# A change to a kernel

A Trainium2 kernel in raw Bass. Each change is traced through the code before it is run; then its result is given, and at the end why.

## The inputs

From the reference program:

~~~python
kernel_name = 'mk_hybrid_d1_jaxref_r4_1fb269'
~~~

The reference program's inputs, by name, type and shape:

~~~text
L0_attn_a_x: float32 [2, 2048, 256]
L0_attn_a_WQ: float32 [256, 256]
L0_attn_a_bQ: float32 [256]
L0_attn_a_WK: float32 [256, 256]
L0_attn_a_bK: float32 [256]
L0_attn_a_WV: float32 [256, 256]
L0_attn_a_bV: float32 [256]
L0_attn_a_WO: float32 [256, 256]
L0_attn_a_bO: float32 [256]
L0_attn_a_WQr: float32 [16, 16]
L0_attn_a_WKr: float32 [16, 16]
L0_attn_b_A_log: float32 [256, 16]
L0_attn_b_D_param: float32 [256]
L0_attn_b_W_bc: float32 [256, 32]
L0_attn_b_W_dt: float32 [256, 64]
L0_attn_b_W_dtproj: float32 [64, 256]
L0_attn_b_b_dtproj: float32 [256]
L0_ffn_router_w: float32 [64, 256]
L0_ffn_w_gate: float32 [64, 256, 192]
L0_ffn_w_up: float32 [64, 256, 192]
L0_ffn_w_down: float32 [64, 192, 256]
L0_ffn_ws_gate_up: float32 [256, 384]
L0_ffn_ws_down: float32 [192, 256]
~~~

## The kernel

This version passes the check below. Parts that the changes do not touch are left out, as marked.

~~~python
from contextlib import ExitStack
import numpy as np
import concourse.bass as bass
from concourse import mybir
F32 = mybir.dt.float32
BF16 = mybir.dt.bfloat16
I32 = mybir.dt.int32
U32 = mybir.dt.uint32
ALU = mybir.AluOpType
ACT = mybir.ActivationFunctionType
AX = mybir.AxisListType
P = 128
BATCH, SEQ, D = 2, 2048, 256
TOK = BATCH * SEQ
TILES = TOK // P
DC = D // P
HEADS, DK = 16, 16
GT = 4
GROUP = GT * P
GROUPS = TOK // GROUP
KT = SEQ // P
QC = SEQ // GROUP
LN_EPS = 1e-5
BANK = 512
EXPERTS, TOP, CAP, FF = 64, 8, 128, 192
FC, FP = 2, 96
# ... lines 27 to 29 left out
Q_PARTS = (0, 1, 0, 1, 2, 0)
K_PARTS = (0, 0, 1, 1, 0, 2)
MAX_PARTS = 4
MAX_ROWS = DK * MAX_PARTS
# ... lines 34 to 42 left out
    def sb(self, name, shape, dt=F32):
        return self.ctx.enter_context(self.nc.sbuf_tensor(f"{self.tag}_{name}", shape, dt))
    def ps(self, name, shape, dt=F32):
        return self.ctx.enter_context(self.nc.psum_tensor(f"{self.tag}_{name}", shape, dt))
    def sem(self, name):
        self.sems.append(self.nc.alloc_semaphore(f"{self.tag}_{name}"))
        return self.sems[-1]
# ... lines 50 to 53 left out
class Chain:
    def __init__(self, eng, sem, start=0):
        self.eng, self.sem, self.start, self.n = eng, sem, start, 0
    def __call__(self, ins):
        self.n += 1
        return ins.then_inc(self.sem, 1)
    def settle(self):
        self.eng.wait_ge(self.sem, v(self.start + self.n))
class Step:
    def __init__(self, eng, turn, a=1, b=0, held=None):
        self.eng, self.turn, self.a, self.b = eng, turn, a, b
# ... lines 65 to 76 left out
def v(x):
    return x.value() if isinstance(x, Step) else x
def early(n, k):
    return isinstance(n, int) and n < k
def turns(eng, body, count, ring, first, last):
    assert (last - first) % ring == 0 and first >= 1
    for n in range(first):
        body(n, n % ring, n // ring, count - 1 - n)
    with eng.Fori(0, (last - first) // ring) as i:
        at = Step(eng, i)
        for n in range(first, first + ring):
            body(at * ring + n, n % ring, at + n // ring, count - last)
    for n in range(last, count):
        body(n, n % ring, n // ring, count - 1 - n)
def tile_of(x_sb, t):
    return x_sb[:, bass.ds(t, 1), :].rearrange("p a d -> p (a d)")
# ... lines 93 to 98 left out
def layer_norm_stats(dve, own, rows, stats, mom, var_ready):
    for j, x in enumerate(rows):
        own(dve.bn_stats(stats[:, j, :], x))
    own.settle()
    own(dve.tensor_tensor(mom[:, 0, :], stats[:, :, 1], stats[:, :, 4], ALU.add))
    own(dve.tensor_tensor(mom[:, 1, :], stats[:, :, 1], stats[:, :, 4], ALU.subtract))
    own(dve.tensor_tensor(mom[:, 2, :], stats[:, :, 2], stats[:, :, 5], ALU.add))
    own.settle()
    own(dve.tensor_tensor(mom[:, 3, :], mom[:, 1, :], mom[:, 1, :], ALU.mult))
    own(dve.tensor_scalar(mom[:, 4, :], mom[:, 0, :], 0.5, None, ALU.mult))
    own(dve.tensor_scalar(mom[:, 2, :], mom[:, 2, :], 1.0 / D, LN_EPS, ALU.mult, ALU.add))
    own.settle()
    dve.scalar_tensor_tensor(out=mom[:, 5, :], in0=mom[:, 3, :], scalar=0.25, in1=mom[:, 2, :],
                             op0=ALU.mult, op1=ALU.add).then_inc(var_ready, 1)
# ... lines 113 to 121 left out
        bcol = {s: m.sb(f"bcol{s}", [P, DC]) for s in "qk"}
        bf = m.sb("bf", [P, 2, DC])
        bv = m.sb("bv", [P, D])
        stats = m.sb("stats", [P, GT, 6])
        mom = m.sb("mom", [P, 6, GT])
        mhalf = m.sb("mhalf", [P, GT])
        rstd = m.sb("rstd", [P, GT])
        xn = m.sb("xn", [P, GT, D])
        xnT = m.sb("xnT", [P, 2, DC, GROUP])
        full = m.sb("full", [P, 2, GROUP])
        rest = m.sb("rest", [P, 2, GROUP])
        parts = m.sb("parts", [P, 2, 4, 3, GROUP], BF16)
        pT = m.ps("pT", [P, DC, BANK])
        pQK = m.ps("pQK", [P, 4, BANK])
        pV = m.ps("pV", [P, 2, BANK])
        w_in = {s: m.sem(f"w_in{s}") for s in "qkv"}
        b_in = m.sem("b_in")
        x_in = [m.sem(f"x_in{n}") for n in range(4)]
        consts = m.sem("consts")
# ... lines 141 to 145 left out
        dve_own = m.sem("dve_own")
        var_ready = m.sem("var_ready")
        rstd_ready = m.sem("rstd_ready")
        xn_ready = m.sem("xn_ready")
        turned = m.sem("turned")
        xnT_ready = m.sem("xnT_ready")
# ... lines 152 to 164 left out
        FIRST, LAST = 2, GROUPS - 2
# ... lines 166 to 176 left out
            def group(n, s, turn, ahead):
                b, col = v(n) // QC, (v(n) % QC) * GROUP
                for j in range(4):
                    sp.wait_ge(parts_ready, v(n * 4 + (j + 1)))
                    side, c2 = (q_dram, k_dram)[j // 2], j % 2
                    dst = side.rearrange("a (b r) n -> r a b n", b=BATCH)
                    sp.dma_start(dst[c2 * P:(c2 + 1) * P, :, bass.ds(b, 1), bass.ds(col, GROUP)]
                                 .rearrange("r a b n -> r a (b n)"), parts[:, s, j, :, :]).then_inc(stored[s], 16)
# ... lines 185 to 196 left out
            def group(n, s, turn, ahead):
                if ahead:
                    rstd_of(n + 1)
                for j in range(4):
                    pool.wait_ge(part1_ready, v(n * 4 + (j + 1)))
                    pool.tensor_tensor(parts[:, s, j, 2, :], rest[:, j % 2, :], parts[:, s, j, 1, :],
                                       ALU.subtract).then_inc(parts_ready, 1)
# ... lines 204 to 216 left out
            def copy_xnT(n, s):
                act.wait_ge(turned, v(n + 1))
                if not early(n, 2):
                    act.wait_ge(v_done, v(n * 2 - 2))
                act.activation(xnT[:, s, :, :], pT[:, :, :], ACT.Copy).then_inc(xnT_ready, 1)
            def group(n, s, turn, ahead):
                for j in range(4):
                    act.wait_ge(qk_done, v(n * 4 + (j + 1)))
                    if j >= 2 or not early(n, 1):
                        act.wait_ge(rest_ready, v(n * 4 + (j - 1)))
                    act.activation(full[:, j % 2, :], pQK[:, j, :], ACT.Identity,
                                   bias=bf[:, j // 2, j % 2:j % 2 + 1]).then_inc(full_ready, 1)
                    if not early(n, 2):
                        act.wait_ge(stored[s], v(turn * 64))
                    act.activation(parts[:, s, j, 0, :], pQK[:, j, :], ACT.Identity,
                                   bias=bf[:, j // 2, j % 2:j % 2 + 1]).then_inc(part0_ready, 1)
                if ahead:
                    copy_xnT(n + 1, (s + 1) % 2)
# ... lines 235 to 248 left out
            def norm(n):
                own = Chain(dve, dve_own, n * OWN_LN)
                rows = [tile_of(x_sb, v(n * GT) + j) for j in range(GT)]
                if early(n, 1):
                    dve.wait_ge(x_in[0], 16)
                elif isinstance(n, int) and n == 2:
                    for c in range(1, 4):
                        dve.wait_ge(x_in[c], 16)
                layer_norm_stats(dve, own, rows, stats, mom, var_ready)
                assert own.n == OWN_LN
                dve.wait_ge(rstd_ready, v(n + 1))
                if not early(n, 1):
                    dve.wait_ge(turned, v(n))
                for j in range(GT):
                    dve.tensor_scalar(xn[:, j, :], rows[j], mom[:, 4, j:j + 1], rstd[:, j:j + 1],
                                      ALU.subtract, ALU.mult).then_inc(xn_ready, 1)
# ... lines 265 to 315 left out
            def turn_group(n):
                pe.wait_ge(xn_ready, v(n * GT + GT))
                if not early(n, 1):
                    pe.wait_ge(xnT_ready, v(n))
                for c in range(DC):
                    for j in range(GT):
                        t = pe.transpose(pT[:, c, j * P:(j + 1) * P], xn[:, j, c * P:(c + 1) * P], ident[:, :])
                t.then_inc(turned, 1)
# ... lines 324 to 350 left out
def phase_attention(nc, io, x_sb, v_sb, num_dram, den_dram, inv_dram, q_dram, k_dram, sums, table):
    SLOTS = 3
    NH = BATCH * HEADS
# ... lines 354 to 363 left out
    FIRST, LAST = 1, NH - 4
# ... lines 365 to 390 left out
        consts = m.sem("consts")
# ... lines 392 to 707 left out
        w_in = m.sem("w_in")
# ... lines 709 to 717 left out
        def cols(g):
            return slice(g * GROUP, (g + 1) * GROUP)
# ... lines 720 to 781 left out
def phase_route(nc, io, tag, x_sb, ident, table, order, xnT_all):
    G = 4
    N = TILES // G
    HT = TILES // 2
    with ExitStack() as ctx:
# ... lines 787 to 791 left out
        stats = m.sb("stats", [P, G, 6])
        mom = m.sb("mom", [P, 6, G])
        mhalf = m.sb("mhalf", [P, G])
        rstd = m.sb("rstd", [P, G])
        rows = m.sb("rows", [P, 2, G, ROW])
        xnT = m.sb("xnT", [P, DC, GROUP])
# ... lines 798 to 808 left out
        pT = m.ps("pT", [P, DC, BANK])
        pL = m.ps("pL", [P, 2, BANK])
        pV = m.ps("pV", [P, BANK])
        VT = pV[:, 0:2 * P]
        w_in = m.sem("w_in")
        consts = m.sem("consts")
# ... lines 815 to 817 left out
        dve_own = m.sem("dve_own")
        var_ready = m.sem("var_ready")
        rstd_ready = m.sem("rstd_ready")
        xn_ready = m.sem("xn_ready")
        turned = m.sem("turned")
        xnT_ready = m.sem("xnT_ready")
# ... lines 824 to 831 left out
        kept = m.sem("kept")
        stored = [m.sem(f"stored{s}") for s in range(2)]
        block = ctx.enter_context(nc.Block())
        FIRST, LAST = 2, N - 2
        @block.sync
        def _(sp):
            sp.dma_start(rw[:, :], io["router_w"]).then_inc(w_in, 16)
            dst = table[0:TOK, :].rearrange("(h t p) c -> p h t c", p=P, h=2)
            def group(n, s, turn, ahead):
                sp.wait_ge(weights, v(n + 1))
                for h in range(2):
                    sp.dma_start(dst[:, h, bass.ds(v(n * 2), 2), :], rows[:, s, 2 * h:2 * h + 2, :])\
                      .then_inc(stored[s], 16)
# ... lines 845 to 848 left out
        def _(pool):
            pool.memset(mhalf[:, :], -0.5).then_inc(consts, 1)
            pool.iota(ranki[:, :], [[-P, TILES]], base=TOK, channel_multiplier=-1).then_inc(consts, 1)
            def group(n, s, turn, ahead):
                pool.wait_ge(var_ready, v(n + 1))
                pool.tensor_tensor(rstd[:, :], mom[:, 5, :], mhalf[:, :], ALU.pow).then_inc(rstd_ready, 1)
            turns(pool, group, N, 2, FIRST, LAST)
        @block.scalar
        def _(act):
            def copy_xnT(n):
                act.wait_ge(turned, v(n + 1))
                if not early(n, 1):
                    act.wait_ge(logits, v(n))
                act.activation(xnT[:, :, :], pT[:, :, :], ACT.Copy).then_inc(xnT_ready, 1)
                act.activation(xnT_all[:, :, bass.ds(v(n * GROUP), GROUP)], pT[:, :, :], ACT.Copy).then_inc(kept, 1)
            def group(n, s, turn, ahead):
                if ahead:
                    copy_xnT(n + 1)
                act.wait_ge(lg_less, v(n + 1))
                if not early(n, 1):
                    act.wait_ge(weights, v(n))
                act.activation(ex[:, :, :], less[:, :, :], ACT.Exp).then_inc(exp_ready, 1)
# ... lines 871 to 874 left out
        def _(dve):
# ... lines 876 to 880 left out
            def moments(n):
                own = Chain(dve, dve_own, n * OWN_LN)
                layer_norm_stats(dve, own, [tile_of(x_sb, v(n * 2) + HT * (q // 2) + q % 2) for q in range(G)],
                                 stats, mom, var_ready)
            def norm(n, s, turn):
                dve.wait_ge(rstd_ready, v(n + 1))
                if not early(n, 2):
                    dve.wait_ge(stored[s], v(turn * 32))
                for q in range(G):
                    dve.tensor_scalar(rows[:, s, q, 0:D], tile_of(x_sb, v(n * 2) + HT * (q // 2) + q % 2),
                                      mom[:, 4, q:q + 1], rstd[:, q:q + 1],
                                      ALU.subtract, ALU.mult).then_inc(xn_ready, 1)
            OWN_LN = 10
            route_own = m.sem("route_own")
            OWN_ROUTE = 1 + 4 + 4 + 1 + 3
            def group(n, s, turn, ahead):
# ... lines 897 to 949 left out
        def _(pe):
            pe.wait_ge(w_in, 16)
            for c in range(DC):
                mm = pe.transpose(pT[:, c, 0:EXPERTS], rw[:, c * P:(c + 1) * P], ident[0:EXPERTS, 0:EXPERTS])
            mm.then_inc(rw_turned, 1)
            pe.wait_ge(rwT_ready, 1)
            def turn_group(n, s):
                pe.wait_ge(xn_ready, v(n * 4 + 4))
                if not early(n, 1):
                    pe.wait_ge(kept, v(n))
                for c in range(DC):
                    for q in range(G):
                        mm = pe.transpose(pT[:, c, q * P:(q + 1) * P], rows[:, s, q, c * P:(c + 1) * P], ident[:, :])
                mm.then_inc(turned, 1)
            def logits_of(n, s):
# ... lines 965 to 967 left out
                for q in range(G):
                    for c in range(DC):
                        mm = pe.matmul(pL[:, s, q * EXPERTS:(q + 1) * EXPERTS], xnT[:, c, q * P:(q + 1) * P],
                                       rwT[:, c, :], start=(c == 0), stop=(c == DC - 1))
                mm.then_inc(logits, 1)
            def group(n, s, turn, ahead):
                if ahead:
                    turn_group(n + 1, (s + 1) % 2)
                    logits_of(n + 1, (s + 1) % 2)
                pe.wait_ge(val_ready, v(n + 1))
                if not early(n, 1):
                    pe.wait_ge(val_out, v(n))
                for j in range(2):
                    mm = pe.transpose(VT[:, j * P:(j + 1) * P], val[:, j, :, :].rearrange("p h e -> p (h e)"),
                                      ident[:, :])
                mm.then_inc(val_turned, 1)
# ... lines 984 to 986 left out
def phase_experts(nc, io, tag, x_sb, ident, order, xnT_all, table, sums):
    R = 6
    WR = 10
    LEAD = 4
    H, BLOCKS = FF // 3, 3
    G = 4
    N = TILES // G
    HT = TILES // 2
    with ExitStack() as ctx:
# ... lines 996 to 1033 left out
        w_in = [m.sem(f"w_in{s}") for s in range(WR)]
        consts = m.sem("consts")
        padded = m.sem("padded")
        x_in = [m.sem(f"x_in{s}") for s in range(R)]
        turned = m.sem("turned")
# ... lines 1039 to 1063 left out
        def _(pool):
# ... lines 1065 to 1094 left out
            for n in range(EXPERTS):
# ... lines 1096 to 1100 left out
                pool.indirect_dma_start(out=sums[n % 2][:, :],
                                        out_offset=bass.IndirectOffsetOnAxis(ap=ids[:, n:n + 1], axis=0),
                                        in_=y[n % R][:, :], in_offset=None, compute_op=ALU.add)\
# ... lines 1104 to 1108 left out
        def _(act):
            def shared_y(n, h):
# ... lines 1111 to 1113 left out
                act.activation(s_y[:, h, :], pY[:, h, :], ACT.Copy).then_inc(s_y_ready, 1)
            def shared(n, s, turn, ahead):
                for f in range(2 * FC):
# ... lines 1117 to 1119 left out
                    act.activation(s_gu[:, s, f, :], s_bank[f], ACT.Silu if f < FC else ACT.Copy).then_inc(s_out, 1)
                    if f % 2 and not early(n, 1):
                        shared_y(n - 1, f // 2)
            turns(act, shared, N, 2, 2, N - 2)
            for h in range(2):
                shared_y(N - 1, h)
            def copy_x(n):
                act.wait_ge(turned, n + 1)
                if n >= 2:
                    act.wait_ge(gated, n - 1)
                act.activation(xT[:, n % 2, :], pX[:, n % 2, 0:DC * P], ACT.Copy).then_inc(xT_ready, 1)
# ... lines 1131 to 1140 left out
        def _(dve):
            own = Chain(dve, ids_own)
            def largest(out, src):
                for k in range(CAP // TOP):
                    own(dve.max(out[:, k * TOP:(k + 1) * TOP], src))
                    own.settle()
                    if k < CAP // TOP - 1:
                        own(dve.match_replace(src, out[:, k * TOP:(k + 1) * TOP], src, 0.0))
                        own.settle()
# ... lines 1150 to 1154 left out
            dve.wait_ge(consts, 1)
# ... lines 1156 to 1158 left out
            own(dve.tensor_scalar(found[:, :], pI[:, 0:EXPERTS], -1.0, float(TOK), ALU.mult, ALU.add))
            own(dve.tensor_scalar(empty[:, :], pI[:, 0:EXPERTS], 0.0, slotf[:, 0:1], ALU.is_equal, ALU.mult))
            own.settle()
            dve.tensor_tensor(ids[:, :], found[:, :], empty[:, :], ALU.add).then_inc(ids_ready, 1)
            def weigh(n):
# ... lines 1164 to 1166 left out
                dve.tensor_scalar(y[n % R][:, :], pY[:, n % 2, 0:D], xg[n % R][:, D + n:D + n + 1], None,
                                  ALU.mult).then_inc(y_ready, 1)
            dve.wait_ge(padded, 2)
            for n in range(EXPERTS):
# ... lines 1171 to 1174 left out
                dve.tensor_tensor(hh[0:H, q, :, :].rearrange("p c n -> p (c n)"), sg[H:P, q, 0:2 * CAP],
                                  pG[H:P, q, CAP:3 * CAP], ALU.mult).then_inc(hh_ready, 1)
                dve.tensor_tensor(hh[H:P, q, 0, :], sg[0:H, q, 2 * CAP:3 * CAP], pG[0:H, q, 2 * CAP:3 * CAP],
                                  ALU.mult).then_inc(hh_ready, 1)
# ... lines 1179 to 1182 left out
        def _(pe):
            pe.wait_ge(s_w_in, 32)
            def shared_down(n, s, h):
# ... lines 1186 to 1188 left out
                for q in range(2):
                    for c in range(FC):
                        at = (2 * h + q) * P
                        mm = pe.matmul(pY[:, h, q * D:(q + 1) * D], s_hh[:, s, c, at:at + P], s_wd[:, c, :],
                                       start=(c == 0), stop=(c == FC - 1))
                mm.then_inc(s_down, 1)
            def shared(n, s, turn, ahead):
                for f in range(2 * FC):
                    if not early(n, 1):
                        pe.wait_ge(s_out, v(n * 4 + (f - 3)))
                    for c in range(DC):
                        mm = pe.matmul(s_bank[f], s_wgu[:, c, f * FP:(f + 1) * FP],
                                       xnT_all[:, c, bass.ds(v(n * GROUP), GROUP)],
                                       start=(c == 0), stop=(c == DC - 1))
                    mm.then_inc(s_gated, 1)
                    if f % 2 and not early(n, 1):
                        shared_down(n - 1, (s + 1) % 2, f // 2)
            turns(pe, shared, N, 2, 2, N - 2)
# ... lines 1207 to 1209 left out
            pe.transpose(pI[:, 0:EXPERTS], slots[:, :], ident[0:EXPERTS, 0:EXPERTS]).then_inc(ids_turned, 1)
            pe.wait_ge(s_out, 4 * N)
            pe.wait_ge(s_y_ready, 2 * N)
            def turn_x(n):
# ... lines 1214 to 1216 left out
                cols = xg[n % R][:, 0:D].rearrange("t (p c) -> t c p", c=DC)
                for c in range(DC):
                    mm = pe.transpose(pX[:, n % 2, c * P:(c + 1) * P], cols[:, c, :], ident[:, :])
                mm.then_inc(turned, 1)
            def down_product(n):
# ... lines 1222 to 1224 left out
                for c in range(2):
                    mm = pe.matmul(pY[:, n % 2, 0:D], hh[:, n % 2, c, :], wd[:, n % WR, c, :],
                                   start=(c == 0), stop=(c == 1))
                mm.then_inc(down, 1)
            turn_x(0)
            pe.wait_ge(padded, 2)
            for n in range(EXPERTS):
# ... lines 1232 to 1235 left out
                pe.wait_ge(w_in[w], 64 * (n // WR + 1))
                if n >= 2:
                    pe.wait_ge(hh_ready, 2 * (n - 1))
                for k in range(BLOCKS):
                    for c in range(DC):
                        mm = pe.matmul(pG[:, q, k * CAP:(k + 1) * CAP], wgu[:, w, c, k * P:(k + 1) * P], xT[:, q, c * P:(c + 1) * P],
                                       start=(c == 0), stop=(c == DC - 1))
                mm.then_inc(gated, 1)
# ... lines 1244 to 1246 left out
def phase_merge(nc, tag, x_sb, sums, out):
    with ExitStack() as ctx:
        m = Mem(nc, ctx, tag)
        part = m.sb("part", [P, GROUPS, 2, GT, D])
# ... lines 1251 to 1254 left out
        def group_of(a, n):
            return a[:, n * GT:(n + 1) * GT, :]
# ... lines 1257 to 1260 left out
        def _(sp):
# ... lines 1262 to 1264 left out
            for n in range(GROUPS):
                sp.wait_ge(added, 2 * n + 2)
                sp.dma_start(group_of(dst, n), group_of(x_sb, n)).then_inc(stored, 16)
            sp.wait_ge(stored, 16 * GROUPS)
        @block.scalar
        def _(act):
            for n in range(GROUPS):
                load(act, n, 1)
        @block.vector
        def _(dve):
            for n in range(GROUPS):
                row = group_of(x_sb, n)
                for q in range(2):
                    dve.wait_ge(s_in[q][n], 16)
                    if q:
                        dve.wait_ge(added, 2 * n + 1)
                    dve.tensor_tensor(row, row, part[:, n, q, :, :], ALU.add).then_inc(added, 1)
            dve.wait_ge(added, 2 * GROUPS)
def ffn(nc, io, tag, x_sb, ident, table, sums, out):
    with ExitStack() as ctx:
        m = Mem(nc, ctx, tag)
        order = m.sb("order", [P, TOK // 2])
        xnT_all = m.sb("xnT_all", [P, DC, TOK])
        phase_route(nc, io, tag + "r", x_sb, ident, table, order, xnT_all)
        phase_experts(nc, io, tag + "e", x_sb, ident, order, xnT_all, table, sums)
        if out is not None:
            phase_merge(nc, tag + "m", x_sb, sums, out)
# ... lines 1292 to 1324 stand in the diff
        merged = [[m.sem(f"merged{q}_{n}") for n in range(GROUPS)] for q in range(2)]
        consts = m.sem("consts")
# ... lines 1327 to 1372 stand in the diff
        def _(pool):
            def merge(n, q):
                if q:
                    pool.wait_ge(merged[0][n], 16)
# ... lines 1377 to 1540 stand in the diff
    STEPS = SPANS * STATES
    KEPT = STEPS - STATES
    BY_POOL = (2, 5, 8, 11, 14)
    B_RING, C_RING, H_RING, HC_RING, D_RING = 4, 2, 4, 3, 4
    YLAG = 2
    with ExitStack() as ctx:
        m = Mem(nc, ctx, tag)
        b_sb = [m.sb(f"b{s}", [P, SPAN]) for s in range(B_RING)]
        c_sb = [m.sb(f"c{s}", [P, SPAN]) for s in range(C_RING)]
        bh = [m.sb(f"bh{s}", [P, DC, SPAN]) for s in range(H_RING)]
        hc = [m.sb(f"hc{s}", [P, DC, SPAN]) for s in range(HC_RING)]
        carry = m.sb("carry", [P, DC, STATES])
        begun = m.sb("begun", [P, 8])
        pC = m.ps("pC", [P, 2, BANK])
        pD = m.ps("pD", [P, D_RING, BANK])
        pY = m.ps("pY", [P, DC, BANK])
        consts = m.sem("consts")
        b_in = [m.sem(f"b_in{s}") for s in range(B_RING)]
        c_in = [m.sem(f"c_in{s}") for s in range(C_RING)]
        c_spread = m.sem("c_spread")
        decay_ready = m.sem("decay_ready")
        bx_ready = m.sem("bx_ready")
        h_ready = m.sem("h_ready")
        kept = m.sem("kept")
        hc_dve = m.sem("hc_dve")
        hc_pool = m.sem("hc_pool")
        summed = m.sem("summed")
        y_ready = m.sem("y_ready")
        from_one = (bx_ready, h_ready, kept, hc_dve, hc_pool, summed, y_ready)
# ... lines 1570 to 1577 left out
        assert STEPS % B_RING == 0 and STEPS % H_RING == 0 and POOLS % C_RING == 0 and DVES % 2 == 0
        def at(b, k):
            return b * SEQ + (k // STATES) * SPAN
        def col(b, k):
            return bass.ds(at(b, k), SPAN)
# ... lines 1583 to 1588 left out
        def _(sp):
            sp.wait_ge(consts, 1)
            with sp.Fori(0, BATCH) as b:
                for k in range(STEPS):
                    n, s = k % STATES, k % B_RING
                    sp.wait_ge(bx_ready, b * STEPS + (max(k - B_RING + 1, 0) + 1))
                    sp.dma_start(b_sb[s][:, :], bc_dram[n:n + 1, col(b, k)].to_broadcast([P, SPAN]))\
                      .then_inc(b_in[s], 16)
                    if by_pool(k):
                        i = pool_before(k)
                        sp.wait_ge(hc_pool, b * POOLS + (max(i - C_RING + 1, 0) + 1))
                        sp.dma_start(c_sb[i % C_RING][:, :],
                                     bc_dram[STATES + n:STATES + n + 1, col(b, k)].to_broadcast([P, SPAN]))\
                          .then_inc(c_in[i % C_RING], 16)
        @block.gpsimd
        def _(pool):
            for i, sem in enumerate(from_one):
                pool.memset(begun[:, i:i + 1], 0.0).then_inc(sem, 1)
            pool.memset(begun[:, 7:8], 0.0).then_inc(consts, 1)
            def inputs(b, k):
# ... lines 1609 to 1616 left out
                if H_RING <= k < KEPT + H_RING:
                    pool.wait_ge(kept, b * KEPT + (k - H_RING + 2))
                pool.tensor_tensor(bh[k % H_RING][:, :, :], du[:, :, col(b, k)],
                                   b_sb[s][:, :].rearrange("p (a n) -> p a n", a=1).to_broadcast([P, DC, SPAN]),
                                   ALU.mult).then_inc(bx_ready, 1)
            def outputs(b, k):
# ... lines 1623 to 1627 left out
                pool.tensor_tensor(hc[hc_slot(k)][:, :, :], bh[k % H_RING][:, :, :],
                                   c_sb[i % C_RING][:, :].rearrange("p (a n) -> p a n", a=1)
                                   .to_broadcast([P, DC, SPAN]), ALU.mult).then_inc(hc_pool, 1)
# ... lines 1631 to 1639 left out
        def _(act):
            act.wait_ge(consts, 1)
            def decays(b, k):
                n = k % STATES
                for c in range(DC):
                    i = DC * k + c
                    act.wait_ge(h_ready, b * (DC * STEPS) + (max(i - D_RING + 1, 0) + 1))
                    act.activation(pD[:, i % D_RING, :], delta[:, c, col(b, k)], ACT.Exp,
                                   scale=negA[:, c, n:n + 1]).then_inc(decay_ready, 1)
            def keep(b, k):
                act.wait_ge(h_ready, b * (DC * STEPS) + (DC * (k + 1) + 1))
                act.activation(carry[:, :, k % STATES:k % STATES + 1], bh[k % H_RING][:, :, SPAN - 1:SPAN],
                               ACT.Copy).then_inc(kept, 1)
# ... lines 1653 to 1660 left out
        def _(dve):
            dve.wait_ge(consts, 1)
            def scans(b, k):
                n = k % STATES
                dve.wait_ge(bx_ready, b * STEPS + (k + 2))
                if k >= STATES:
                    dve.wait_ge(kept, b * KEPT + (k - STATES + 2))
                for c in range(DC):
                    i = DC * k + c
                    dve.wait_ge(decay_ready, b * (DC * STEPS) + (i + 1))
                    dve.tensor_tensor_scan(bh[k % H_RING][:, c, :], pD[:, i % D_RING, :], bh[k % H_RING][:, c, :],
                                           0.0 if k < STATES else carry[:, c, n:n + 1],
                                           ALU.mult, ALU.add).then_inc(h_ready, 1)
            def outputs(b, k):
# ... lines 1675 to 1679 left out
                dve.tensor_tensor(hc[hc_slot(k)][:, :, :], bh[k % H_RING][:, :, :],
                                  pC[:, i % 2:i % 2 + 1, :].to_broadcast([P, DC, SPAN]), ALU.mult).then_inc(hc_dve, 1)
            def total(b, k):
                dve.wait_ge(summed, b * STEPS + (k + 2))
                for c in range(DC):
                    x_c = xnT[:, c, col(b, k)]
                    dve.scalar_tensor_tensor(out=x_c, in0=x_c, scalar=dcol[:, c:c + 1], in1=pY[:, c, :],
                                             op0=ALU.mult, op1=ALU.add).then_inc(y_ready, 1)
# ... lines 1688 to 1697 left out
        def _(pe):
            pe.wait_ge(consts, 1)
            def spread(b, k):
                i = dve_before(k)
                pe.wait_ge(hc_dve, b * DVES + (max(i - 1, 0) + 1))
                pe.matmul(pC[:, i % 2, :], sel[:, STATES + k % STATES, :], bc3[:, col(b, k)],
                          start=True, stop=True).then_inc(c_spread, 1)
            def total(b, k):
# ... lines 1706 to 1712 left out
                for c in range(DC):
                    mm = pe.matmul(pY[:, c, :], ident[:, :], hc[hc_slot(k)][:, c, :],
                                   start=(n == 0), stop=(n == STATES - 1))
                mm.then_inc(summed, 1)
# ... lines 1717 to 1724 left out
def phase_ssm_out(nc, tag, x_sb, yT, ident):
    with ExitStack() as ctx:
# ... lines 1727 to 1730 left out
        turned = m.sem("turned")
# ... lines 1732 to 1751 left out
        def _(pe):
            def pair(n, s, turn, ahead):
# ... lines 1754 to 1756 left out
                for t in range(2):
                    for c in range(DC):
                        mm = pe.transpose(pY[:, s, t * D + c * P:t * D + (c + 1) * P],
# ... lines 1760 to 1762 left out
def state_space(nc, io, x_sb, sums, ident):
    with ExitStack() as ctx:
        m = Mem(nc, ctx, "ssm")
        xnT = m.sb("xnT", [P, DC, TOK])
        negA = m.sb("negA", [P, DC, STATES])
        dcol = m.sb("dcol", [P, DC])
        delta = m.sb("delta", [P, DC, TOK])
        du = m.sb("du", [P, DC, TOK])
        bc3 = m.sb("bc3", [3 * BC, TOK], BF16)
        sel = m.sb("sel", [3 * BC, BC, P], BF16)
        bc_dram = nc.dram_tensor("scan_rows", [BC, TOK], F32, kind="Internal").ap()
# ... lines 1774 to 1776 left out
def build(nc, io, out):
    q_dram = nc.dram_tensor("query_parts", [3, BATCH * D, SEQ], BF16, kind="Internal").ap()
    k_dram = nc.dram_tensor("key_parts", [3, BATCH * D, SEQ], BF16, kind="Internal").ap()
# ... lines 1780 to 1785 left out
    with ExitStack() as ctx:
        m = Mem(nc, ctx, "all")
        ident = m.sb("ident", [P, P])
        x_sb = m.sb("x", [P, TILES, D])
# ... lines 1790 to 1802 left out
def kernel(**inputs):
# ... lines 1804 to 1806 left out
    arrays, io = {}, {}
    for prefix, names in NAMES.items():
        for name in names:
            a = np.ascontiguousarray(inputs[prefix + name])
            arrays[f"in_{name}"] = a
            io[name] = nc.dram_tensor(f"in_{name}", a.shape, mybir.dt.from_np(a.dtype), kind="ExternalInput").ap()
# ... lines 1813 to 1816 left out
~~~

## The check

Each version is built for the chip and then run in the instruction-level simulator with its race detector on. The run must end, and the outputs must be finite and agree with the reference within bounds. A version can fail by a data race, a semaphore race, a deadlock, NaN or inf, wrong values, a read of memory that it has not written, or a refusal by the build. The simulator fills memory that was never written with NaN and refuses most reads of bytes that still belong to an earlier tile. The race detector takes semaphore waits and drains, with what follows from them, as order. Queue order serves between TensorE's matmuls and transposes, except in the row-tile case below; on another engine it does not order a compute instruction's write after an earlier compute instruction's read, whatever the distance. It also counts as data races, when nothing orders them, two engines on one PSUM bank and 32-partition quadrant, reads included; two matmuls from different row tiles of one tiling mode into one bank and quadrant; and two Pool instructions in which different Q7 cores both read or both write the same 16 partitions, the cores being counted from each operand's start partition. A wait on an engine's compute instruction covers its earlier compute instructions. Most reads of SBUF or PSUM bytes last written under another tensor's name are refused, padding included.

## Change 1, to the kernel above

~~~diff
--- before.py
+++ after.py
@@ -1292,33 +1292,30 @@
 STATES, DT_RANK = 16, 64
 BC = 2 * STATES
 def phase_ssm_in(nc, io, tag, x_sb, sums, ident, xnT, delta, du, bc3, negA, dcol, sel, bc_dram):
+    BATCHES = ((0,), (1,), (2, 3), (4, 5), (6, 7))
+    SETS = ((0, 1, 2), (3, 4, 5), (6, 7))
+    DEPTH = 3
+    OUTS = DT_RANK + BC
     with ExitStack() as ctx:
         m = Mem(nc, ctx, tag)
-        wdt = m.sb("wdt", [P, DC, DT_RANK])
-        wbc = m.sb("wbc", [P, DC, 3 * BC])
+        w1 = m.sb("w1", [P, DC, OUTS])
         wdp = m.sb("wdp", [DT_RANK, D])
         bcol = m.sb("bcol", [P, DC])
         alog = m.sb("alog", [P, DC, STATES])
-        stats = m.sb("stats", [P, GT, 6])
-        mom = m.sb("mom", [P, 6, GT])
-        mhalf = m.sb("mhalf", [P, GT])
-        rstd = m.sb("rstd", [P, GT])
-        xn = m.sb("xn", [P, GT, D])
-        low = m.sb("low", [DT_RANK, GROUP])
+        stats = m.sb("stats", [P, TILES, 6])
+        mom = m.sb("mom", [P, 6, TILES])
+        mhalf = m.sb("mhalf", [P, TILES])
+        rstd = m.sb("rstd", [P, TILES])
+        shift = m.sb("shift", [P, TILES])
+        xn = m.sb("xn", [P, 2, GT, D])
+        low = m.sb("low", [DT_RANK, 2, GROUP])
         bc_row = m.sb("bc_row", [BC, 2, GROUP])
-        bc_hi = m.sb("bc_hi", [3 * BC, GROUP], BF16)
-        bc_mid = m.sb("bc_mid", [3 * BC, GROUP], BF16)
-        bc_rest = m.sb("bc_rest", [3 * BC, GROUP])
+        bc_rest = m.sb("bc_rest", [2 * BC, GROUP])
         size = m.sb("size", [P, DC, GROUP])
-        pos = m.sb("pos", [P, DC, GROUP])
-        e = m.sb("e", [P, DC, GROUP])
-        ln = m.sb("ln", [P, DC, GROUP])
-        e1 = m.sb("e1", [P, DC, GROUP])
-        lost = m.sb("lost", [P, DC, GROUP])
-        fixed = m.sb("fixed", [P, DC, GROUP])
-        pT = m.ps("pT", [P, DC, BANK])
-        pL = m.ps("pL", [P, BANK])
-        pB = m.ps("pB", [P, BANK])
+        near = m.sb("near", [P, DC, GROUP])
+        lost = m.sb("lost", [P, DEPTH, DC, GROUP])
+        pT = m.ps("pT", [P, 2, DC, BANK])
+        pP = m.ps("pP", [P, 2, BANK])
         pD = m.ps("pD", [P, DC, BANK])
         w_in = m.sem("w_in")
         a_ready = m.sem("a_ready")
@@ -1327,46 +1324,40 @@
         dve_own = m.sem("dve_own")
         var_ready = m.sem("var_ready")
         rstd_ready = m.sem("rstd_ready")
+        shift_ready = m.sem("shift_ready")
         xn_ready = m.sem("xn_ready")
         turned = m.sem("turned")
         xnT_ready = m.sem("xnT_ready")
         projected = m.sem("projected")
         low_ready = m.sem("low_ready")
         hi_ready = m.sem("hi_ready")
-        hi_placed = m.sem("hi_placed")
-        bc_own = m.sem("bc_own")
+        row_ready = m.sem("row_ready")
         bc_ready = m.sem("bc_ready")
-        row_ready = m.sem("row_ready")
         row_stored = [m.sem(f"row_stored{s}") for s in range(2)]
         dt_done = m.sem("dt_done")
         size_ready = m.sem("size_ready")
         pos_ready = m.sem("pos_ready")
         e_ready = m.sem("e_ready")
+        lost_ready = m.sem("lost_ready")
         ln_ready = m.sem("ln_ready")
-        soft_own = m.sem("soft_own")
-        delta_ready = m.sem("delta_ready")
         du_ready = m.sem("du_ready")
         block = ctx.enter_context(nc.Block())
-        FIRST, LAST = 2, GROUPS - 2
-        def cols(a, n):
-            at = bass.ds(v(n * GROUP), GROUP)
-            return a[:, :, at] if len(a.shape) == 3 else a[:, at]
+        def cols(n):
+            return slice(n * GROUP, (n + 1) * GROUP)
+        def batch_of(n):
+            return [n in of for of in BATCHES].index(True)
         @block.sync
         def _(sp):
-            sp.dma_start(wdt[:, :, :], io["W_dt"].rearrange("(c p) r -> p c r", p=P)).then_inc(w_in, 16)
-            sp.dma_start(wdp[:, :], io["W_dtproj"]).then_inc(w_in, 16)
             with nc.allow_non_contiguous_dma(reason="short rows of small weights"):
-                for r in range(3):
-                    sp.dma_start(wbc[:, :, BC * r:BC * r + BC],
-                                 io["W_bc"].rearrange("(c p) n -> p c n", p=P)).then_inc(w_in, 16)
+                sp.dma_start(w1[:, :, 0:DT_RANK], io["W_dt"].rearrange("(c p) r -> p c r", p=P)).then_inc(w_in, 16)
+                sp.dma_start(w1[:, :, DT_RANK:OUTS], io["W_bc"].rearrange("(c p) n -> p c n", p=P)).then_inc(w_in, 16)
                 sp.dma_start(bcol[:, :], io["b_dtproj"].rearrange("(c p) -> p c", p=P)).then_inc(w_in, 16)
                 sp.dma_start(dcol[:, :], io["D_param"].rearrange("(c p) -> p c", p=P)).then_inc(w_in, 16)
                 sp.dma_start(alog[:, :, :], io["A_log"].rearrange("(c p) n -> p c n", p=P)).then_inc(w_in, 16)
-            def group(n, s, turn, ahead):
-                sp.wait_ge(row_ready, v(n + 1))
-                sp.dma_start(bc_dram[:, bass.ds(v(n * GROUP), GROUP)], bc_row[:, s, :]).then_inc(row_stored[s], 16)
+            sp.dma_start(wdp[:, :], io["W_dtproj"]).then_inc(w_in, 16)
             for n in range(GROUPS):
-                group(n, n % 2, n // 2, GROUPS - 1 - n)
+                sp.wait_ge(row_ready, n + 1)
+                sp.dma_start(bc_dram[:, cols(n)], bc_row[:, n % 2, :]).then_inc(row_stored[n % 2], 16)
             for s in range(2):
                 sp.wait_ge(row_stored[s], 16 * GROUPS // 2)
         @block.gpsimd
@@ -1377,164 +1368,187 @@
                 src = sums[q][0:TOK, :].rearrange("(t p) d -> p t d", p=P)
                 pool.dma_start(x_sb[:, n * GT:(n + 1) * GT, :], src[:, n * GT:(n + 1) * GT, :], accum_op=ALU.add)\
                     .then_inc(merged[q][n], 16)
-            def first_merges():
-                for n in range(GROUPS):
-                    merge(n, 0)
-                for n in range(4):
-                    merge(n, 1)
-            pool.memset(mhalf[:, :], -0.5).then_inc(consts, 1)
-            first_merges()
-            pool.memset(sel[:, :, :], 0.0).then_inc(consts, 1)
-            for r in range(3):
+            def scales(b):
+                at = slice(BATCHES[b][0] * GT, (BATCHES[b][-1] + 1) * GT)
+                pool.wait_ge(var_ready, b + 1)
+                pool.tensor_tensor(rstd[:, at], mom[:, 5, at], mhalf[:, at], ALU.pow).then_inc(rstd_ready, 1)
+                pool.wait_ge(rstd_ready, b + 1)
+                pool.tensor_tensor(shift[:, at], mom[:, 4, at], rstd[:, at], ALU.mult).then_inc(shift_ready, 1)
+            def choose(r):
                 pool.wait_ge(consts, 2 + r)
                 pool.affine_select(out=sel[:, :, :], in_=sel[:, :, :], compare_op=ALU.not_equal, fill=1.0,
                                    base=-BC * r, pattern=[[-1, BC], [0, P]], channel_multiplier=1)\
                     .then_inc(consts, 1)
-            def product(n):
-                pool.wait_ge(delta_ready, v(n + 1))
-                pool.wait_ge(xnT_ready, v(n * 2 + 2))
-                pool.tensor_tensor(cols(du, n), cols(delta, n), cols(xnT, n), ALU.mult).then_inc(du_ready, 1)
-            def group(n):
-                pool.wait_ge(var_ready, v(n + 1))
-                pool.tensor_tensor(rstd[:, :], mom[:, 5, :], mhalf[:, :], ALU.pow).then_inc(rstd_ready, 1)
-                if n + 4 < GROUPS:
-                    merge(n + 4, 1)
-                if n:
-                    product(n - 1)
-            for n in range(GROUPS):
-                group(n)
-            product(GROUPS - 1)
-            pool.wait_ge(du_ready, GROUPS)
+            for n in range(3):
+                merge(n, 0)
+            pool.memset(mhalf[:, :], -0.5).then_inc(consts, 1)
+            merge(0, 1)
+            merge(3, 0)
+            pool.memset(sel[:, :, :], 0.0).then_inc(consts, 1)
+            merge(1, 1)
+            merge(4, 0)
+            scales(0)
+            merge(2, 1)
+            merge(5, 0)
+            scales(1)
+            merge(3, 1)
+            merge(6, 0)
+            merge(7, 0)
+            choose(0)
+            merge(4, 1)
+            merge(5, 1)
+            scales(2)
+            merge(6, 1)
+            merge(7, 1)
+            choose(1)
+            scales(3)
+            choose(2)
+            scales(4)
             pool.wait_ge(consts, 5)
         @block.scalar
         def _(act):
-            act.wait_ge(w_in, 16 * 8)
+            act.wait_ge(w_in, 16 * 6)
             act.activation(alog[:, :, :], alog[:, :, :], ACT.Exp).then_inc(a_ready, 1)
+            def norm(n):
+                act.wait_ge(shift_ready, batch_of(n) + 1)
+                if n >= 2:
+                    act.wait_ge(turned, n - 1)
+                for j in range(GT):
+                    k = n * GT + j
+                    act.activation(xn[:, n % 2, j, :], x_sb[:, k, :], ACT.Identity, scale=rstd[:, k:k + 1],
+                                   bias=shift[:, k:k + 1]).then_inc(xn_ready, 1)
             def copy_xnT(n):
-                act.wait_ge(turned, v(n + 1))
-                act.activation(cols(xnT, n), pT[:, :, :], ACT.Copy).then_inc(xnT_ready, 2)
-            def group(n, s, turn, ahead):
-                act.wait_ge(projected, v(n * 2 + 1))
-                if not early(n, 1):
-                    act.wait_ge(dt_done, v(n))
-                act.activation(low[:, :], pL[0:DT_RANK, :], ACT.Copy).then_inc(low_ready, 1)
-                act.wait_ge(projected, v(n * 2 + 2))
-                if not early(n, 1):
-                    act.wait_ge(bc_ready, v(n * 2))
-                act.activation(bc_hi[:, :], pB[0:3 * BC, :], ACT.Copy).then_inc(hi_ready, 1)
-                if not early(n, 2):
-                    act.wait_ge(row_stored[s], v(turn * 16))
-                act.activation(bc_row[:, s, :], pB[0:BC, :], ACT.Copy).then_inc(row_ready, 1)
-                act.wait_ge(hi_ready, v(n + 1))
-                act.activation(cols(bc3, n)[0:BC, :], bc_hi[0:BC, :], ACT.Copy).then_inc(hi_placed, 1)
-                act.wait_ge(dt_done, v(n + 1))
-                if not early(n, 1):
-                    act.wait_ge(e_ready, v(n))
+                act.wait_ge(turned, n + 1)
+                act.activation(xnT[:, :, cols(n)], pT[:, n % 2, :, :], ACT.Copy).then_inc(xnT_ready, 1)
+            def projections(n):
+                act.wait_ge(projected, n + 1)
+                if n >= 2:
+                    act.wait_ge(dt_done, n - 1)
+                act.activation(low[:, n % 2, :], pP[0:DT_RANK, n % 2, :], ACT.Copy).then_inc(low_ready, 1)
+                act.activation(bc3[0:BC, cols(n)], pP[DT_RANK:OUTS, n % 2, :], ACT.Copy).then_inc(hi_ready, 1)
+                if n >= 2:
+                    act.wait_ge(row_stored[n % 2], 16 * (n // 2))
+                    act.wait_ge(bc_ready, n - 1)
+                act.activation(bc_row[:, n % 2, :], pP[DT_RANK:OUTS, n % 2, :], ACT.Copy).then_inc(row_ready, 1)
+            def steps(n):
+                act.wait_ge(dt_done, n + 1)
+                if n >= 1:
+                    act.wait_ge(e_ready, n)
                 for c in range(DC):
-                    act.activation(size[:, c, :], pD[:, c, :], ACT.Abs, bias=bcol[:, c:c + 1])\
-                       .then_inc(size_ready, 1)
-                act.wait_ge(size_ready, v(n * 2 + 2))
-                if not early(n, 1):
-                    act.wait_ge(delta_ready, v(n))
-                act.activation(e[:, :, :], size[:, :, :], ACT.Exp, scale=-1.0).then_inc(e_ready, 1)
-                if ahead:
-                    copy_xnT(n + 1)
-                act.wait_ge(e_ready, v(n + 1))
-                act.activation(ln[:, :, :], e[:, :, :], ACT.Ln, bias=1.0).then_inc(ln_ready, 1)
-            copy_xnT(0)
-            turns(act, group, GROUPS, 2, FIRST, LAST)
-            act.wait_ge(xnT_ready, 2 * GROUPS)
-            act.wait_ge(hi_placed, GROUPS)
+                    act.activation(size[:, c, :], pD[:, c, :], ACT.Abs, bias=bcol[:, c:c + 1]).then_inc(size_ready, 1)
+                for c in range(DC):
+                    act.activation(delta[:, c, cols(n)], pD[:, c, :], ACT.Relu, bias=bcol[:, c:c + 1])\
+                       .then_inc(pos_ready, 1)
+                act.wait_ge(size_ready, DC * (n + 1))
+                act.activation(du[:, :, cols(n)], size[:, :, :], ACT.Exp, scale=-1.0).then_inc(e_ready, 1)
+            def logarithm(n):
+                act.wait_ge(lost_ready, n + 1)
+                act.activation(du[:, :, cols(n)], du[:, :, cols(n)], ACT.Ln, bias=1.0).then_inc(ln_ready, 1)
+            norm(0)
+            for n in range(GROUPS):
+                copy_xnT(n)
+                if n + 1 < GROUPS:
+                    norm(n + 1)
+                projections(n)
+                steps(n)
+                for of in SETS:
+                    if n == of[-1]:
+                        for k in of:
+                            logarithm(k)
+            act.wait_ge(xnT_ready, GROUPS)
         @block.vector
         def _(dve):
+            own = Chain(dve, dve_own)
+            def moments(b):
+                of = BATCHES[b]
+                at = slice(of[0] * GT, (of[-1] + 1) * GT)
+                for n in of:
+                    dve.wait_ge(merged[1][n], 16)
+                    for j in range(GT):
+                        own(dve.bn_stats(stats[:, n * GT + j, :], x_sb[:, n * GT + j, :]))
+                own.settle()
+                own(dve.tensor_tensor(mom[:, 0, at], stats[:, at, 1], stats[:, at, 4], ALU.add))
+                own(dve.tensor_tensor(mom[:, 1, at], stats[:, at, 1], stats[:, at, 4], ALU.subtract))
+                own(dve.tensor_tensor(mom[:, 2, at], stats[:, at, 2], stats[:, at, 5], ALU.add))
+                own.settle()
+                own(dve.tensor_tensor(mom[:, 3, at], mom[:, 1, at], mom[:, 1, at], ALU.mult))
+                own(dve.tensor_scalar(mom[:, 4, at], mom[:, 0, at], -0.5, None, ALU.mult))
+                own(dve.tensor_scalar(mom[:, 2, at], mom[:, 2, at], 1.0 / D, LN_EPS, ALU.mult, ALU.add))
+                own.settle()
+                dve.scalar_tensor_tensor(out=mom[:, 5, at], in0=mom[:, 3, at], scalar=0.25, in1=mom[:, 2, at],
+                                         op0=ALU.mult, op1=ALU.add).then_inc(var_ready, 1)
+            def parts(n):
+                dve.wait_ge(hi_ready, n + 1)
+                dve.wait_ge(row_ready, n + 1)
+                own(dve.tensor_tensor(bc_rest[BC:2 * BC, :], bc_row[:, n % 2, :], bc3[0:BC, cols(n)], ALU.subtract))
+                own.settle()
+                own(dve.tensor_copy(bc3[BC:2 * BC, cols(n)], bc_rest[BC:2 * BC, :]))
+                own.settle()
+                dve.tensor_tensor(bc3[2 * BC:3 * BC, cols(n)], bc_rest[BC:2 * BC, :], bc3[BC:2 * BC, cols(n)],
+                                  ALU.subtract).then_inc(bc_ready, 1)
+            def losses(n):
+                dve.wait_ge(e_ready, n + 1)
+                own(dve.tensor_scalar(near[:, :, :], du[:, :, cols(n)], 1.0, -1.0, ALU.add, ALU.add))
+                own.settle()
+                dve.tensor_tensor(lost[:, n % DEPTH, :, :], du[:, :, cols(n)], near[:, :, :], ALU.subtract)\
+                   .then_inc(lost_ready, 1)
+            def finish(n):
+                kept = lost[:, n % DEPTH, :, :]
+                dve.wait_ge(ln_ready, n + 1)
+                own(dve.tensor_tensor(kept, du[:, :, cols(n)], kept, ALU.add))
+                own.settle()
+                dve.wait_ge(pos_ready, DC * (n + 1))
+                own(dve.tensor_tensor(delta[:, :, cols(n)], kept, delta[:, :, cols(n)], ALU.add))
+                own.settle()
+                dve.wait_ge(xnT_ready, n + 1)
+                dve.tensor_tensor(du[:, :, cols(n)], delta[:, :, cols(n)], xnT[:, :, cols(n)], ALU.mult)\
+                   .then_inc(du_ready, 1)
             dve.wait_ge(a_ready, 1)
             dve.tensor_scalar(negA[:, :, :], alog[:, :, :], -1.0, None, ALU.mult).then_inc(a_ready, 1)
-            dve.wait_ge(consts, 1)
-            OWN_LN, OWN_BC, OWN_SOFT = 10, 2, 3
-            def norm(n):
-                own = Chain(dve, dve_own, n * OWN_LN)
-                dve.wait_ge(merged[1][n], 16)
-                layer_norm_stats(dve, own, [tile_of(x_sb, v(n * GT) + j) for j in range(GT)], stats, mom, var_ready)
-                assert own.n == OWN_LN
-                dve.wait_ge(rstd_ready, v(n + 1))
-                if not early(n, 1):
-                    dve.wait_ge(turned, v(n))
-                for j in range(GT):
-                    dve.tensor_scalar(xn[:, j, :], tile_of(x_sb, v(n * GT) + j), mom[:, 4, j:j + 1], rstd[:, j:j + 1],
-                                      ALU.subtract, ALU.mult).then_inc(xn_ready, 1)
-            def group(n, s, turn, ahead):
-                if ahead:
-                    norm(n + 1)
-                own = Chain(dve, bc_own, n * OWN_BC)
-                dve.wait_ge(hi_ready, v(n + 1))
-                dve.wait_ge(row_ready, v(n + 1))
-                if not early(n, 1):
-                    dve.wait_ge(bc_ready, v(n * 2))
-                own(dve.tensor_tensor(bc_rest[:, :], pB[0:3 * BC, :], bc_hi[:, :], ALU.subtract))
-                own.settle()
-                own(dve.tensor_copy(bc_mid[:, :], bc_rest[:, :]))
-                own.settle()
-                dve.tensor_copy(cols(bc3, n)[BC:2 * BC, :], bc_mid[BC:2 * BC, :]).then_inc(bc_ready, 1)
-                dve.tensor_tensor(cols(bc3, n)[2 * BC:3 * BC, :], bc_rest[2 * BC:3 * BC, :], bc_mid[2 * BC:3 * BC, :],
-                                  ALU.subtract).then_inc(bc_ready, 1)
-                dve.wait_ge(size_ready, v(n * 2 + 2))
-                if not early(n, 1):
-                    dve.wait_ge(delta_ready, v(n))
-                for c in range(DC):
-                    dve.tensor_scalar(pos[:, c, :], pD[:, c, :], bcol[:, c:c + 1], 0.0, ALU.add, ALU.max)\
-                       .then_inc(pos_ready, 1)
-                own = Chain(dve, soft_own, n * OWN_SOFT)
-                dve.wait_ge(e_ready, v(n + 1))
-                own(dve.tensor_scalar(e1[:, :, :], e[:, :, :], 1.0, -1.0, ALU.add, ALU.add))
-                own.settle()
-                own(dve.tensor_tensor(lost[:, :, :], e[:, :, :], e1[:, :, :], ALU.subtract))
-                own.settle()
-                dve.wait_ge(ln_ready, v(n + 1))
-                own(dve.tensor_tensor(fixed[:, :, :], ln[:, :, :], lost[:, :, :], ALU.add))
-                own.settle()
-                dve.wait_ge(pos_ready, v(n * 2 + 2))
-                dve.tensor_tensor(cols(delta, n), fixed[:, :, :], pos[:, :, :], ALU.add).then_inc(delta_ready, 1)
-            norm(0)
+            moments(0)
+            moments(1)
             for n in range(GROUPS):
-                group(n, n % 2, n // 2, GROUPS - 1 - n)
-            dve.wait_ge(delta_ready, GROUPS)
-            dve.wait_ge(bc_ready, 2 * GROUPS)
+                parts(n)
+                if n >= DEPTH:
+                    finish(n - DEPTH)
+                losses(n)
+                if n in (0, 2, 3):
+                    moments({0: 2, 2: 3, 3: 4}[n])
+            for n in range(GROUPS - DEPTH, GROUPS):
+                finish(n)
+            dve.wait_ge(du_ready, GROUPS)
+            dve.wait_ge(bc_ready, GROUPS)
             dve.wait_ge(a_ready, 2)
         @block.tensor
         def _(pe):
-            pe.wait_ge(w_in, 16 * 8)
+            pe.wait_ge(w_in, 16 * 6)
             def turn_group(n):
-                pe.wait_ge(xn_ready, v(n * 4 + 4))
-                if not early(n, 1):
-                    pe.wait_ge(xnT_ready, v(n * 2))
+                pe.wait_ge(xn_ready, GT * (n + 1))
+                if n >= 2:
+                    pe.wait_ge(xnT_ready, n - 1)
                 for c in range(DC):
                     for q in range(GT):
-                        mm = pe.transpose(pT[:, c, q * P:(q + 1) * P], xn[:, q, c * P:(c + 1) * P], ident[:, :])
+                        mm = pe.transpose(pT[:, n % 2, c, q * P:(q + 1) * P], xn[:, n % 2, q, c * P:(c + 1) * P],
+                                          ident[:, :])
                 mm.then_inc(turned, 1)
-            def group(n, s, turn, ahead):
-                pe.wait_ge(xnT_ready, v(n * 2 + 2))
-                if not early(n, 1):
-                    pe.wait_ge(low_ready, v(n))
+            turn_group(0)
+            for n in range(GROUPS):
+                pe.wait_ge(xnT_ready, n + 1)
+                if n >= 2:
+                    pe.wait_ge(row_ready, n - 1)
                 for c in range(DC):
-                    mm = pe.matmul(pL[0:DT_RANK, :], wdt[:, c, :], cols(xnT, n)[:, c, :],
+                    mm = pe.matmul(pP[0:OUTS, n % 2, :], w1[:, c, :], xnT[:, c, cols(n)],
                                    start=(c == 0), stop=(c == DC - 1))
                 mm.then_inc(projected, 1)
-                if not early(n, 1):
-                    pe.wait_ge(bc_ready, v(n * 2))
+                pe.wait_ge(low_ready, n + 1)
+                if n >= 1:
+                    pe.wait_ge(pos_ready, DC * n)
+                    pe.wait_ge(size_ready, DC * n)
                 for c in range(DC):
-                    mm = pe.matmul(pB[0:3 * BC, :], wbc[:, c, :], cols(xnT, n)[:, c, :],
-                                   start=(c == 0), stop=(c == DC - 1))
-                mm.then_inc(projected, 1)
-                pe.wait_ge(low_ready, v(n + 1))
-                if not early(n, 1):
-                    pe.wait_ge(pos_ready, v(n * 2))
-                for c in range(DC):
-                    mm = pe.matmul(pD[:, c, :], wdp[:, c * P:(c + 1) * P], low[:, :], start=True, stop=True)
+                    mm = pe.matmul(pD[:, c, :], wdp[:, c * P:(c + 1) * P], low[:, n % 2, :], start=True, stop=True)
                 mm.then_inc(dt_done, 1)
-                if ahead:
+                if n + 1 < GROUPS:
                     turn_group(n + 1)
-            turn_group(0)
-            turns(pe, group, GROUPS, 2, FIRST, LAST)
 def phase_scan(nc, tag, ident, xnT, delta, du, bc3, negA, dcol, sel, bc_dram):
     SPAN = GROUP
     SPANS = SEQ // SPAN
~~~

### Trace

1. The diff, in order.
   - Buffers: `w1` replaces `wdt`/`wbc`. `stats`, `mom`, `mhalf` and `rstd` span all 32 tiles, and `shift` is new. `xn` and `low` get two slots, `near` is new, `lost` gets three. `e`, `ln`, `pos`, `fixed`, `bc_hi` and `bc_mid` go.
   - PSUM: `pT` [2, DC], `pP` [2], `pD` [DC].
   - Semaphores: `shift_ready` and `lost_ready` arrive; `hi_placed`, `bc_own`, `soft_own` and `delta_ready` go.
   - Sync: six weight loads, static row stores.
   - Pool: merges interleaved with five `scales`; the du product leaves.
   - ScalarE: normalises, writes `bc3[0:BC]`, `delta` and `du`, and takes logarithms in sets.
   - VectorE: batched moments, `parts`, `losses`, `finish`; its `consts` wait goes.
   - TensorE: one 96-row projection, two-slot transposes.

2. Space. PSUM is 4 + 2 + 2 = 8 banks, exactly the total. The new SBUF locals come to about 42.8 KB per partition. With `x`, `ident`, `xnT`, `delta`, `du`, `bc3` and `sel` (about 148 KB) the sum is near 191 KB, against roughly 208 KiB usable. It fits with more than 5 KiB spare.

3. Weights. The six loads are two into `w1`, then `bcol`, `dcol`, `alog`, `wdp`. Both consumers wait for `16 * 6`. Columns 0:64 and 64:96 of `w1` are both written. Closed.

4. Operand legality. `pP[0:OUTS, n % 2, :]` is 96 rows by 512 fp32, one bank. ScalarE reads `pP[DT_RANK:OUTS]` from partition 64 and writes partition 0, 32 rows. In `parts`, the first subtraction reads `bc_row` and `bc3[0:BC]`, both from partition 0, and writes from 32. The last reads `bc_rest[BC:2*BC]` and `bc3[BC:2*BC]`, both from 32, and writes from 64. Each pair of SBUF inputs shares a quadrant, as the VectorE page of the Trainium skill asks.

5. Two-slot rings.
   - `norm(2)` waits `turned` ≥ 1, so group 0's transposes have read `xn` slot 0.
   - `turn_group(2)` waits `xnT_ready` ≥ 1, the copy out of `pT` slot 0.
   - The projection of group 2 waits `row_ready` ≥ 1. That is the last of ScalarE's three reads of `pP` slot 0, so the earlier two are covered.
   - `low` slot 0 is rewritten after `dt_done` ≥ 1.
   - `bc_row` at n=2 waits `row_stored[0]` ≥ 16 and `bc_ready` ≥ 1; at n=7, `row_stored[1]` ≥ 48 and `bc_ready` ≥ 6. Both name group n-2.
   - `pD` at group n waits `pos_ready` and `size_ready` ≥ 2n.

   Banks in use by two engines differ.

6. Is `bc_rest`, a single slot, rewritten in `parts(n+1)` before the last subtraction of `parts(n)` has read it? That subtraction increments only `bc_ready`. `losses(n)` then issues an `own` instruction and settles, and a wait on a later VectorE instruction covers the earlier one. `near` is protected the same way by the settles in `parts(n+1)`. `lost` slot 0 is written by `losses(3)` after `finish(0)` has settled its addition out of it.

7. `du` as scratch. Exp writes it (`e_ready`). `losses` reads it twice, ending with `lost_ready`. Ln rewrites it after `lost_ready` ≥ n+1, and `finish` reads it after `ln_ready` ≥ n+1. The settled `kept` addition precedes the final product into `du`. Relu puts `delta` in place before `pos_ready` ≥ 2(n+1), and `xnT` is waited for. All are closed by those lines.

8. Can the sets deadlock? ScalarE at n=2 runs logarithms 0 to 2 after `steps(2)` and needs `lost_ready` 3. VectorE reaches `losses(2)` with no `finish` before it. At n=3, `finish(0)` needs `ln_ready` 1, already given. At n=5, logarithms 3 to 5 need `losses(5)`, behind `finish(2)`, which needs `ln_ready` 3. At n=7, `losses(7)` sits behind `finish(4)`, whose logarithm ran at n=5.
   Batches: `norm(2)` at n=1 needs `shift_ready` 3, from `moments(2)` after `losses(0)`, and `steps(0)` is already issued. `norm(4)` at n=3 needs `moments(3)`, after `losses(2)`. `norm(6)` at n=5 needs `moments(4)`, after `losses(3)`. Pool issues merges (2,1) and (3,1) before `scales(2)`, (4,1) and (5,1) before `scales(3)`, and (6,1) and (7,1) before `scales(4)`. No cycle.

9. Arithmetic. `mom[4]` is now minus the mean, `shift` is minus mean times `rstd`, and Identity gives x·rstd + shift. The variance keeps its 0.25 and 1/D factors. Softplus remains relu + ln(1+e) + (e − ((1+e) − 1)). `bc3` keeps its three rows of parts, high, middle, low. Values should hold.

10. `merge(n, 1)` waits `merged[0][n]`, and `moments` waits `merged[1][n]` for each group. ScalarE's read of `x_sb` follows through `var_ready` and `shift_ready`. `shift` is computed after `pool.wait_ge(rstd_ready, b + 1)`. Each `choose(r)` waits `2 + r`, and the last count is 5.

11. Is `mhalf` ordered before its first read? Formerly VectorE's `dve.wait_ge(consts, 1)` and Pool's `choose` waits stood before the pow. Now `scales(0)` precedes `choose(0)` and its only wait before the pow is `var_ready` 1. That count descends from `merged[1][0]`, a DMA that Pool issued after the memset. The Trainium skill's GPSIMD page has each core start an instruction only after finishing its own share of the previous one. The memset and the pow both start at partition 0, so the same core owns the same rows, with another memset and DMA issues between. On the machine the value is present. Whether the detector credits the DMA issue or that queue order is not settled by the printed lines, so this stays a residual risk.

12. Ends of the block: VectorE waits `du_ready` and `bc_ready` at 8, sync waits both store counts at 64, Pool waits `consts` 5, ScalarE waits `xnT_ready` 8.

13. The rings, the deferred logarithms, the formulas and the operands hold on every schedule. The riskiest new access is the pow's read of `mhalf` in `scales(0)`. It is carried by the path from the memset through `merge(0, 1)` and `pool.wait_ge(var_ready, b + 1)`, together with per-core order. If the detector refuses that path, the outcome is a data race. The forecast is a pass, with that doubt kept.

Verdict before the run: it passes the check (chance of passing: 69 in 100).

### Result

The version failed with a data race.

~~~text
RaceCondition: Single-core race (core 0)
READ(si_mhalf) without proper synchronization with prior op WRITE(si_mhalf) which is Pool instruction #377, but this READ is only synchronized with Pool instructions through #373.
Prior Instruction I-17112 :  PL Memset out=[dt.float32@si_mhalf_set:[[32, 128], [1, 32]]] mode=Const constant=3204448256  update:S[si_consts]++1
Current Instruction I-17121 :  PL TensorTensor wait:S[si_var_ready]>=1 out=[dt.float32@si_rstd_set:[[32, 128], [1, 4]]] in=[dt.float32@si_mom_set+160:[[192, 128], [1, 4]], dt.float32@si_mhalf_set:[[32, 128], [1, 4]]] op=AluOpType.pow  update:S[si_rstd_ready]++1
~~~

## Trying a fix

Step 11's doubt is the fault: the memset of `mhalf`, Pool #377, is unordered before the pow in `scales(0)`, whose `var_ready` wait covers Pool only through #373. One wait for `consts` 2, both memsets' increments, orders it for all five `scales`.

~~~diff
--- before.py
+++ after.py
@@ -1388,4 +1388,5 @@
             merge(1, 1)
             merge(4, 0)
+            pool.wait_ge(consts, 2)
             scales(0)
             merge(2, 1)
~~~

The wait names the increments of both memsets, so the read of `mhalf` follows its write. Both memsets are issued earlier on Pool and wait for nothing later, so no deadlock arises. `consts` stands at 2 until `choose(0)`, which comes after the wait, so no increment races it, and the final count stays 5. No space changes. The main doubt is a second fault that this early stop hid in the rebuilt loops or arithmetic. Chance of passing: 82 in 100.

The patched version passed the check.

The run confirms that the unordered read of `mhalf` was the last fault the check could find here; the patched version was not run on a chip. The patch cures the fault. It also makes the first pow wait for the memset of `sel`, which the read does not need, though that memset already stands ahead of the pow in Pool's queue. The interleaved merges and all five `scales` stay.

## Why change 1 failed

The check states the deciding rule: waits and drains, with what follows from them, order accesses, and between compute instructions queue order alone serves only TensorE's matmuls and transposes, except in the row-tile case. Before the change, `dve.wait_ge(consts, 1)` stood ahead of the moments that raise `var_ready`, and Pool's own `choose`-type waits preceded any pow.

The race was not tried on a chip. By the GPSIMD page of the Trainium skill, each core serves the same partitions in the memset and in the pow, and takes up an instruction after its own share of the one before; the check does not count that as order.

The trace in hindsight. Step 11 reached the exact pair and both lost protections, then went wrong in how it weighed them. It said that the count "descends from `merged[1][0]`, a DMA that Pool issued after the memset", and left open whether "the detector credits the DMA issue or that queue order".

The stated check had already settled this: between compute instructions queue order is credited only for TensorE's matmuls and transposes, except in the row-tile case, and issuing `merge(0, 1)` is not a wait on the memset. Listing the waits on `consts` would have shown none on Pool before `scales(0)` and none left on VectorE.

Step 13 then let the path through `merge(0, 1)` carry the access, although its first link is only queue order. The per-core argument concerned the machine, while the forecast concerned the detector.

The steps on space, rings and deadlock, 2, 5 and 8, hold, and the patched version keeps everything that they describe.

To carry over. When a change removes another engine's wait on a setup semaphore, or moves a consumer ahead of its own engine's waits on it, check that some remaining wait still covers the setup write. A DMA issued after a Pool memset does not show this check that the memset has finished.
